# A change to a kernel

A Trainium2 kernel in raw Bass. Each change is traced through the code before it is run; then its result is given, and at the end why.

## The inputs

The reference program's inputs, by name, type and shape:

~~~text
x: float32 [4, 512, 512]
ctx_2048: float32 [4, 512, 512]
mask_BxS2_bk0: bool [4, 512]
L0_attn_in_proj_w: float32 [2320, 512]
L0_attn_out_proj_w: float32 [512, 1024]
L0_attn_D: float32 [16]
L0_attn_dt_bias: float32 [16]
L0_attn_A_log: float32 [16]
L0_attn_bnorm_w: float32 [128]
L0_attn_cnorm_w: float32 [128]
L0_attn_ln_w: float32 [512]
L0_attn_ln_b: float32 [512]
L0_ffn_W_r: float32 [512, 1]
L0_ffn_b_r: float32 [1]
L0_ffn_W1: float32 [512, 2048]
L0_ffn_b1: float32 [2048]
L0_ffn_W2: float32 [2048, 512]
L0_ffn_b2: float32 [512]
L0_ffn_position_ids: int32 [4, 1024]
L0_ffn_cache_position: int32 [1024]
L1_attn_weight_qkv: float32 [768, 512]
L1_attn_weight_proj: float32 [512, 512]
L1_ffn_w1: float32 [1408, 512]
L1_ffn_w2: float32 [512, 1408]
L1_ffn_w3: float32 [1408, 512]
~~~

## The kernel

This version passes the check below. Parts that the changes do not touch are left out, as marked.

~~~python
from contextlib import ExitStack
import numpy as np
import concourse.bass as bass
from concourse import mybir
F32 = mybir.dt.float32
F32R = mybir.dt.float32r
BF16 = mybir.dt.bfloat16
F8 = mybir.dt.float8e4
U32 = mybir.dt.uint32
U8 = mybir.dt.uint8
ALU = mybir.AluOpType
ACT = mybir.ActivationFunctionType
AX = mybir.AxisListType
SIZE = {F32: 4, F32R: 4, BF16: 2, U8: 1, F8: 1}
P = 128
BATCH, SEQ, D = 4, 512, 512
NT = BATCH * SEQ // P
TPB = SEQ // P
KD = D // P
EPS = 1e-5
DI, DS, NH, HD = 1024, 128, 16, 64
DPROJ = 2 * DI + 2 * DS + NH
HG = 4
NG = NH // HG
# ... lines 25 to 31 left out
QKV = AKV * AGS
SCALE = float(D) ** -0.5
ASCALE = float(AHD) ** -0.5
HID = 1408
KH = HID // P
ABS, QUARTERS = 8, 4
MAGIC = 1.5 * 2.0 ** 23
FP8_MAX = 448.0
HANDED_ON = {"squared": ("bc_squared", NT), "d_mean": ("bc_turned", NT), "e_mean": ("bcT_ready", NT),
             "f_mean": ("pair_done", NT), "e_centred": ("cb_ready", NT), "e_back": ("xs_ready", 2 * NT), "f_centred": ("sums_done", NT),
# ... lines 42 to 52 stand in the diff
    def __init__(self, engine, sig):
        self.engine, self.sig, self.seen = engine, sig, {}
    def wait_ge(self, name, count):
        if self.seen.get(name, 0) < count:
            self.engine.wait_ge(self.sig(name), count + HANDED_ON.get(name, (name, 0))[1])
            self.seen[name] = count
# ... lines 59 to 64 left out
class Banks:
    def __init__(self, banks, held):
        self.banks, self.held, self.now = banks, held, 0.0
        self.free = dict.fromkeys(range(len(banks)), 0.0)
        self.of, self.let_go = {}, {}
    def claim(self, w, key, name, count, longer=0):
        at = min(self.free, key=self.free.get)
        if at in self.let_go:
            w.wait_ge(*self.let_go[at])
        self.let_go[at] = (name, count)
        self.of[key] = self.banks[at]
        long, after = self.held[key[0]]
        self.now += long
        self.free[at] = self.now + after + longer
        return self.banks[at]
# ... lines 80 to 82 left out
        for at in some:
            del self.free[at]
class Region:
    def __init__(self, nc, start, end):
        self.nc, self.at, self.end = nc, start, end
    def room(self, shape, dt):
        size = SIZE[dt]
        for extent in shape[1:]:
            size *= extent
        return -(-size // 32) * 32
    def one(self, name, shape, dt=F32):
        at, self.at = self.at, self.at + self.room(shape, dt)
        assert self.at <= self.end, (name, self.at, self.end)
        return self.nc.alloc_sbuf_tensor_at(name, list(shape), dt, offset=at)
    def ring(self, name, count, shape, dt=F32):
        return [self.one(f"{name}_{n}", shape, dt) for n in range(count)]
def decoder_kernel(nc, x_in, ctx_in, ctxT_in, mask_in, win_in, wout_in, d_in, dtb_in, alog_in, bw_in, cw_in,
                   lnw_in, lnb_in, wr_in, br_in, w1_in, b1_in, w2_in, b2_in, wqkv_in, wproj_in,
                   f1_in, f2_in, f3_in, out):
    with ExitStack() as top:
        signals = {}
        def sig(name):
            name = HANDED_ON.get(name, (name, 0))[0]
            if name not in signals:
                signals[name] = top.enter_context(nc.semaphore(name))
# ... lines 108 to 114 stand in the diff
            "e": (3.5, 2), "g": (0.8, 2), "h": (0.8, 3), "down": (2.4, 2), "fq": (0.5, 2), "hT": (0.5, 3)})
        top_end = nc.sbuf_usable_end // 32 * 32
        fixed = Region(nc, -(-nc.sbuf_base // 32) * 32, top_end)
        x = fixed.ring("x", NT, [P, D])
        ident, ones = fixed.one("ident", [P, P]), fixed.one("ones", [P, 1])
        mhalf = fixed.one("mhalf", [P, 8])
        b_sum = fixed.one("b_sum", [P, NT])
        ph = Region(nc, fixed.at, top_end)
        win_hi, win_lo = (ph.one(n, [P, KD, DPROJ], F32R) for n in ("win_hi", "win_lo"))
        win_end = ph.at
        wout_hi, wout_lo = (ph.one(n, [P, DI // P, D], F32R) for n in ("wout_hi", "wout_lo"))
# ... lines 126 to 135 stand in the diff
        un = ph.one("un", [P, D])
        a_uT_hi, a_uT_lo = (ph.ring(n, 2, [P, KD, P], F32R) for n in ("a_uT_hi", "a_uT_lo"))
# ... lines 138 to 150 stand in the diff
        y = ph.ring("y", 2, [P, DI])
        land_at.append(ph.at)
        yT_hi, yT_lo = ph.one("yT_hi", [P, DI], F32R), ph.one("yT_lo", [P, DI], F32R)
        off = ph.one("off", [P, 512])
        state = ph.one("state", [P, DI])
        land = [Region(nc, at, top_end).one(f"land_{n}", [P, KD * 512]) for n, at in enumerate(land_at)]
# ... lines 157 to 166 left out
        def stats_by(g):
# ... lines 168 to 178 stand in the diff
            return land[lands[n]][:, 0:KD * todo[n][3]].rearrange("p (k n) -> p k n", k=KD)
        def heads(ap, a, b):
            return ap[:, a:b].unsqueeze(2).broadcast_to([P, b - a, HD])
# ... lines 182 to 189 stand in the diff
        rt = Region(nc, fixed.at, top_end)
        gathered_hi, gathered_lo = (rt.one(n, [P, KD, BATCH * SLOTS], F32R) for n in ("gathered_hi", "gathered_lo"))
        place_start = rt.at
        place = rt.ring("place", BATCH, [P, SEQ])
        route = rt.ring("route", BATCH, [P, 8, TPB])
        place_end = rt.at
        early = Region(nc, place_start, place_end)
# ... lines 197 to 220 left out
        ph = Region(nc, rt.at, qtmp_start)
        ctx_start = ph.at
        ctx = ph.ring("ctx", 2, [P, TPB, D])
        ctx_lo = Region(nc, ctx_start, ph.at).ring("ctx_lo", 2, [P, TPB, D], F32R)
        ctx_hi = ph.one("ctx_hi", [P, TPB, D], F32R)
# ... lines 226 to 231 left out
        before = ph.one("before", [P, P])
# ... lines 233 to 237 left out
        pT_hi, pT_lo = ph.ring("pT_hi", 2, [P, SEQ], F32R), ph.one("pT_lo", [P, SEQ], F32R)
# ... lines 239 to 246 left out
        ph = Region(nc, rt.at, qtmp_start)
# ... lines 248 to 293 left out
        at = spread("at", 1, [P, 3, BATCH * AH])[0]
# ... lines 295 to 339 left out
        def tensor_program(e):
# ... lines 341 to 347 left out
            def turn(bank, src, n, idn):
                for k in range(n):
                    made = e.transpose(bank[:, k * P:(k + 1) * P], src[:, k * P:(k + 1) * P], idn[:])
                return made
            def keep_busy(bank, count):
                for _ in range(count):
                    e.matmul(bank[:, 0:P], ident[:], ident[:], start=True, stop=True)
            def turn_un(i):
                bank = banks.claim(w, ("un", i), "un_scaled", i + 1)
                w.wait_ge("consts", 2)
                if i == 0:
                    keep_busy(bank, 14)
                w.wait_ge("u_ready", i + 1)
                turn(bank, un, KD, ident).then_inc(sig("u_turned"), 1)
            def project(i, n):
# ... lines 363 to 368 left out
                w.wait_ge("win_lo", n + 1)
                w.wait_ge("uT_lo", i + 1)
                hi, lo = a_uT_hi[i % 2], a_uT_lo[i % 2]
                product(bank[:, 0:b - a], [pair for k in range(KD) for pair in thrice(
                    hi[:, k, :], lo[:, k, :], win_hi[:, k, a:b], win_lo[:, k, a:b])]).then_inc(sig("projected"), 1)
            def turn_bc(m):
                bank = banks.claim(w, ("bcT", m), "bcT_ready", m + 1)
                w.wait_ge("bc_scaled", m + 1)
                for n in range(2):
                    made = e.transpose(bank[:, n * P:(n + 1) * P], bc_half(m, n)[:], ident[:])
                made.then_inc(sig("bc_turned"), 1)
# ... lines 380 to 412 stand in the diff
                oi, _ = order_of(m)
                bank = banks.claim(w, ("off", m, n), "off_scaled", 2 * oi + n + 1)
                w.wait_ge("bcT_ready", m + 1)
                w.wait_ge("state_ready", 2 * oi + 2)
                e.matmul(bank[:], cT[:], state[:, n * 512:(n + 1) * 512], start=True, stop=True).then_inc(
# ... lines 418 to 447 left out
            def turn_u(i):
                bank = banks.claim(w, ("u", i), "uT_hi", NT + i + 1)
                w.wait_ge("u_ready", NT + i + 1)
                turn(bank, b_u[i % 2], KD, ident).then_inc(sig("u_turned"), 1)
# ... lines 452 to 460 left out
            project(0, 0)
# ... lines 462 to 470 stand in the diff
                if new:
                    project(i, 0)
                if i == 2:
                    state_product(0)
# ... lines 475 to 496 stand in the diff
                if mix:
# ... lines 498 to 505 stand in the diff
                if mix:
                    off_product(m, 1)
                    y_product(m, 1)
# ... lines 509 to 523 left out
            def recall(i):
# ... lines 525 to 529 left out
                for k in range(TPB):
                    w.wait_ge("ctx_lo", 2 * b + k // 2 + 1)
                    cols = slice(k * P, (k + 1) * P)
# ... lines 533 to 806 left out
        def vector_program(e):
# ... lines 808 to 836 left out
            def low_uT(i):
                w.wait_ge("uT_hi", i + 1)
                e.tensor_tensor(a_uT_lo[i % 2][:].rearrange("p k n -> p (k n)"), un[:],
                                a_uT_hi[i % 2][:].bitcast(F32).rearrange("p k n -> p (k n)"),
                                ALU.subtract).then_inc(sig("uT_lo"), 1)
            def low_piece(n):
                w.wait_ge("win_hi", n + 1)
                hi, lo, _, _ = todo[n]
                e.tensor_tensor(lo, piece_view(n), hi.bitcast(F32), ALU.subtract).then_inc(sig("win_lo"), 1)
            def dt_raw(i):
                bank = banks.of["proj0", i, 0]
# ... lines 848 to 854 stand in the diff
                bank = banks.of["proj0", i, 0]
                w.wait_ge("bc_rms", 2 * i + 2)
                for n in range(2):
                    made = e.tensor_scalar(bc_half(i, n)[:], bank[:, n * DS:(n + 1) * DS],
                                           sq[i % 2][:, 2 + n:3 + n], None, ALU.mult)
                made.then_inc(sig("bc_scaled"), 1)
            def turned_bc(m):
# ... lines 862 to 865 left out
# ... lines 866 to 892 stand in the diff
                w.wait_ge("cb_ready", m + 1)
                e.scalar_tensor_tensor(out=wgt[q][:], in0=wgt[q][:], scalar=1.0,
                                       in1=cb[:].unsqueeze(1).broadcast_to([P, HG, P]), op0=ALU.min,
                                       op1=ALU.mult).then_inc(sig("w_ready"), 1)
            def scale_off(m, n):
                if m % TPB == 0:
                    return
                oi, _ = order_of(m)
                half = NH // 2
# ... lines 902 to 905 left out
                e.tensor_tensor(by_head(off[:]), by_head(banks.of["off", m, n][:]),
                                heads(ex[m % 2][:, 0, :], n * half, (n + 1) * half), ALU.mult).then_inc(
                    sig("off_scaled"), 1)
            def gate_y(m, n):
                cols = slice(n * 512, (n + 1) * 512)
# ... lines 911 to 915 left out
                part = y[m % 2][:, cols]
# ... lines 917 to 919 left out
                e.tensor_tensor(part, part, zs[m % 2][:, cols], ALU.mult).then_inc(sig("y_gated"), 1)
            def gate_z(i, n):
                part = zs[i % 2][:, n * 512:(n + 1) * 512]
# ... lines 923 to 934 left out
            def add_state(m):
# ... lines 936 to 939 left out
                for n in range(2):
                    bank, part = banks.of["state", m, n], state[:, n * 512:(n + 1) * 512]
# ... lines 942 to 949 left out
            def low_yT(k, n):
                cols = slice(n * 512, (n + 1) * 512)
# ... lines 952 to 959 left out
            def memory_limits(n):
# ... lines 961 to 963 left out
                flat = wq[:, b].rearrange("p k n -> p (k n)")
# ... lines 965 to 974 left out
# ... lines 975 to 1004 stand in the diff
                if 2 < i < NT - 1:
                    normal(i + 1)
                if mix and i > 1:
                    turned_bc(m)
                if i == 2:
                    add_state(0)
                if i == 2:
# ... lines 1012 to 1043 left out
                if mix:
                    gate_y(m, 0)
                if new:
# ... lines 1047 to 1054 stand in the diff
                    a_stats((i + 3) // TPB + 1)
                if new:
                    gate_z(i, 1)
                if i == 1:
# ... lines 1059 to 1073 stand in the diff
                    add_mixed(k)
                if mix and i not in (1, NT - 1):
# ... lines 1076 to 1146 left out
                e.tensor_scalar(wc, wc, br[:], None, ALU.add).then_inc(sig("weighed"), 1)
# ... lines 1148 to 1185 left out
                e.tensor_tensor(gathered_lo[:, :, slots], banks.of["rows", b][:].rearrange("p (k s) -> p k s", k=KD),
                                gathered_hi[:, :, slots].bitcast(F32), ALU.subtract).then_inc(sig("gathered_lo"), 1)
# ... lines 1188 to 1206 left out
                e.tensor_scalar(inv, inv, FP8_MAX, None, ALU.mult).then_inc(sig("scale_step"), 1)
# ... lines 1208 to 1541 left out
        def scalar_program(e):
# ... lines 1543 to 1546 left out
            def scale_x(i):
# ... lines 1548 to 1550 left out
                e.activation(x[i][:], x[i][:], ACT.Identity, bias=a_rs[b % 2][:, 4, c:c + 1],
                             scale=a_rs[b % 2][:, 3, c:c + 1]).then_inc(sig("x_scaled"), 1)
            def high_uT(i):
# ... lines 1554 to 1556 left out
                e.activation(a_uT_hi[i % 2][:].rearrange("p k n -> p (k n)"), un[:], ACT.Copy).then_inc(sig("uT_hi"), 1)
            def square_bc(i):
# ... lines 1559 to 1564 left out
                for n in range(2):
                    made = e.activation(bc_half(i, n)[:], bank[:, n * DS:(n + 1) * DS], ACT.Square,
                                        accum_out=sq[i % 2][:, n:n + 1])
# ... lines 1568 to 1574 stand in the diff
                w.wait_ge("dt_log", 3 * i + 2)
                e.activation(lg, lg, ACT.Ln, bias=1.0).then_inc(sig("dt_log"), 1)
            def keep_xs(i, n):
                w.wait_ge("projected", 5 * i + 2 + n)
                if i >= 2:
                    w.wait_ge("y_done", 2 * (i - 2) + 2)
                    w.wait_ge("y_skip", i - 1)
                    w.wait_ge("state_done", 2 * state_count(i - 2))
                e.activation(xs[i % 2][:, n * 512:(n + 1) * 512], banks.of["proj_x", i, 1 + n][:], ACT.Copy).then_inc(
                    sig("xs_ready"), 1)
            def tanh_z(i, n):
                w.wait_ge("projected", 5 * i + 4 + n)
                if i >= 2:
                    w.wait_ge("y_gated", 2 * (i - 2) + 2)
                e.activation(zs[i % 2][:, n * 512:(n + 1) * 512], banks.of["proj_z", i, 3 + n][:], ACT.Tanh,
                             scale=0.5).then_inc(sig("z_tanh"), 1)
            def exp_sums(m):
                w.wait_ge("sums_done", m + 1)
# ... lines 1593 to 1626 stand in the diff
                    w.wait_ge("out_done", k)
                else:
                    w.wait_ge("win_lo", NP)
                e.activation(yT_hi[:, n * 512:(n + 1) * 512], banks.of["yT", k, n][:], ACT.Copy).then_inc(
# ... lines 1631 to 1651 left out
            def keep_uT(i):
# ... lines 1653 to 1655 left out
                e.activation(b_uT[i % 2][:], banks.of["u", i][:], ACT.Copy).then_inc(sig("uT_hi"), 1)
# ... lines 1657 to 1663 left out
            e.activation(nega[:], nega[:], ACT.Exp).then_inc(sig("nega_exp"), 1)
            log_dt(0)
# ... lines 1666 to 1676 stand in the diff
                m, k = i - 1, i - 2
                new, mix, old = i < NT, m < NT, 0 <= k
                if mix:
                    exp_sums(m)
                if i + 1 < NT:
                    scale_x(i + 1)
                if i == 1:
                    high_piece(5)
                if mix:
                    exp_decay(m, 0)
                if i == 1:
                    exp_decay(0, 1)
                if new:
                    square_bc(i)
                    log_dt(i)
                if i == 1:
                    high_piece(6)
                if mix and i > 1:
                    exp_decay(m, 1)
                if i + 1 < NT:
                    high_uT(i + 1)
                if new:
                    keep_xs(i, 0)
                    keep_xs(i, 1)
                if old:
# ... lines 1702 to 1716 stand in the diff
# ... lines 1717 to 1720 left out
                if i == NT + 1:
                    keep_uT(1)
# ... lines 1723 to 1729 stand in the diff
# ... lines 1730 to 1732 left out
                e.activation(u3[b % 2][:, c, :], x[i][:], ACT.Identity, bias=route[b][:, 0, c:c + 1],
                             scale=route[b][:, 1, c:c + 1]).then_inc(sig("v_ready"), 1)
# ... lines 1735 to 2035 left out
        def gpsimd_program(e):
            w = Waits(e, sig)
            def diagonal(ap, start, op, pattern, slope, fill, name, n):
                e.memset(ap, start).then_inc(sig(name), 1)
                w.wait_ge(name, n + 1)
                e.affine_select(out=ap, in_=ap, compare_op=op, fill=fill, base=0, pattern=[[pattern, P]],
                                channel_multiplier=slope).then_inc(sig(name), 1)
            def stat_rows(g):
                b, first, end = groups[g]
# ... lines 2045 to 2054 left out
                e.tensor_scalar(tmp, var, 1.0 + EPS, EPS * EPS, ALU.mult, ALU.add).then_inc(sig("stat_step"), 1)
                w.wait_ge("stat_step", stats_by(g) - 1)
                e.tensor_tensor(rr, tmp, half, ALU.pow).then_inc(sig("stat_step"), 1)
            def more_stats(g):
# ... lines 2059 to 2061 left out
                e.tensor_scalar(tmp, var, EPS, 1.0, ALU.add, ALU.mult).then_inc(sig("stat_step"), 1)
                w.wait_ge("stat_step", n + 3)
                e.tensor_tensor(r1, tmp, half, ALU.pow).then_inc(sig("stat_step"), 1)
                w.wait_ge("stat_step", n + 4)
                e.tensor_scalar(gain, r1, 1.0, 1.0, ALU.add, ALU.mult).then_inc(sig("stat_step"), 1)
                e.tensor_tensor(tmp, mean, r1, ALU.mult).then_inc(sig("stat_step"), 1)
                w.wait_ge("stat_step", n + 6)
                e.tensor_scalar(shift, tmp, -1.0, 1.0, ALU.mult, ALU.mult).then_inc(sig("stat_step"), 1)
            def root_bc(i):
                s = sq[i % 2]
                w.wait_ge("bc_squared", i + 1)
                e.tensor_scalar(s[:, 0:2], s[:, 0:2], 1.0 / DS, EPS, ALU.mult, ALU.add).then_inc(sig("bc_rms"), 1)
                w.wait_ge("bc_rms", 2 * i + 1)
# ... lines 2075 to 2128 stand in the diff
                    w.wait_ge("y_turned", 2 * (m - 2) + 2)
                else:
                    w.wait_ge("win_lo", 6)
                w.wait_ge("small_loaded", 48)
                e.tensor_tensor(by_head(y[m % 2][:]), by_head(xs[m % 2][:]), heads(dvec, 0, NH), ALU.mult).then_inc(
                    sig("y_skip"), 1)
            def add_off(m, n):
# ... lines 2136 to 2138 left out
                cols = slice(n * 512, (n + 1) * 512)
# ... lines 2140 to 2181 left out
            def hide_masked(n):
# ... lines 2183 to 2188 left out
                e.tensor_scalar(hidden[b][:], masks[b][:], -1.0, 1e30, ALU.add, ALU.mult).then_inc(
                    sig("hidden"), 1)
            diagonal(ident[:], 0.0, ALU.not_equal, -1, 1, 1.0, "consts", 0)
            e.memset(ones[:], 1.0).then_inc(sig("consts"), 1)
            e.memset(mhalf[:], -0.5).then_inc(sig("consts"), 1)
            diagonal(upto[:], 1.0, ALU.is_ge, 1, -1, 0.0, "consts", 4)
# ... lines 2195 to 2202 stand in the diff
            more_stats(0)
            more_stats(1)
            for i in range(1, NT + 2):
                m = i - 1
                new, mix = i < NT, m < NT
                if new:
# ... lines 2209 to 2211 left out
                if new:
# ... lines 2213 to 2215 left out
                if i > 2 and i + 2 < NT and (i + 2) % TPB == 0:
                    stats((i + 2) // TPB + 1)
# ... lines 2218 to 2224 stand in the diff
                if mix:
# ... lines 2226 to 2240 left out
            def keep_factors(n):
# ... lines 2242 to 2244 left out
                shift, scale, acc = (route[b][:, k, :] for k in (0, 1, 5))
# ... lines 2246 to 2254 left out
            def by_block(b, n, scale):
                part = wq[:, b].rearrange("p k n -> p (k n)")[:, n * 2 * SEQ:(n + 1) * 2 * SEQ]
# ... lines 2257 to 2262 left out
                e.tensor_tensor(view, view, scale, ALU.mult).then_inc(sig("q_step"), 1)
# ... lines 2264 to 2267 left out
                e.tensor_tensor(half_memory(b, n), half_memory(b, n), qtmp[:], ALU.add).then_inc(sig("q_step"), 1)
# ... lines 2269 to 2275 left out
                e.tensor_tensor(view, view, scale, ALU.mult).then_inc(sig("q_step"), 1)
# ... lines 2277 to 2428 left out
        def sync_program(e):
            w = Waits(e, sig)
            def load_x(b):
                for i in range(max(1, b * TPB), (b + 1) * TPB):
                    e.dma_start(x[i][:], x_in[i]).then_inc(sig(f"x_loaded_{b}"), 16)
            def load_piece(n):
# ... lines 2435 to 2440 stand in the diff
                else:
                    w.wait_ge("x_mixed", NT)
                if b == BATCH - 1:
                    w.wait_ge("ctx_lo", 2)
# ... lines 2445 to 2449 left out
                e.dma_start(masks[b][:], mask_in[b:b + 1, :].broadcast_to([P, SEQ])).then_inc(
# ... lines 2451 to 2460 left out
            def load_stage(n, half):
                cols = slice(half * KD * HID // 2, (half + 1) * KD * HID // 2)
# ... lines 2463 to 2477 left out
            for dst, src in ((dtb, dtb_in), (nega, alog_in)):
                e.dma_start(dst[:], src.broadcast_to([P, NH])).then_inc(sig("x_first"), 16)
            load_piece(4)
            e.dma_start(dvec[:], d_in.broadcast_to([P, NH])).then_inc(sig("small_loaded"), 16)
            for dst, src in ((bw, bw_in), (cw, cw_in)):
# ... lines 2483 to 2491 stand in the diff
            e.dma_start(br[:], br_in.broadcast_to([P, 1])).then_inc(sig("small_loaded"), 16)
            load_memory(1)
            e.dma_start(b1[:], b1_in).then_inc(sig("small_loaded"), 16)
            e.dma_start(b2[:], b2_in.broadcast_to([P, D])).then_inc(sig("small_loaded"), 16)
# ... lines 2496 to 2588 left out
~~~

## The check

Each version is built for the chip and then run in the instruction-level simulator with its race detector on. The run must end, and the outputs must be finite and agree with the reference within bounds. A version can fail by a data race, a semaphore race, a deadlock, NaN or inf, wrong values, a read of memory that it has not written, or a refusal by the build. The simulator fills memory that was never written with NaN and refuses most reads of bytes that still belong to an earlier tile.

## Change 1, to the kernel above

~~~diff
--- before.py
+++ after.py
@@ -42,11 +42,10 @@
              "f_scale": ("ex_ready", NT), "f_rounded": ("y_skip", NT), "h_scale": ("x_scaled", NT),
              "oT_lo": ("z_ready", 2 * NT), "wproj_hi": ("yT_hi", 2 * NT), "wproj_lo": ("yT_lo", 2 * NT),
              "h_rounded": ("out_done", NT), "h_gain": ("bc_scaled", NT), "v_ready": ("y_done", 2 * NT),
-             "q_step": ("y_gated", 2 * NT), "u_mean": ("cum_shaped", 2 * NT), "v_mean": ("y_added", 2 * NT),
+             "q_step": ("y_gated", 2 * NT), "v_mean": ("y_added", 2 * NT),
              "tops_made": ("z_tanh", 2 * NT), "limits_made": ("dt_log", 3 * NT), "limits_turned": ("bc_rms", 2 * NT),
-             "scale_step": ("cum_done", NT), "weighed": ("cum_hi", NT), "picked": ("cum_lo", NT),
-             "pT_lo": ("decay_exp", 4 * NT), "ctx_hi": ("decay_summed", 4 * NT), "ctx_lo": ("w_ready", 4 * NT),
-             "early_up": ("far_rows", 17), "early_h": ("xs_weighted", 3 * BATCH), "early_h_lo": ("cum_spread", 4 * NT)}
+             "scale_step": ("cum_done", NT), "weighed": ("cum_kept", NT), "picked": ("neg_cum", NT),
+             "pT_lo": ("decay_exp", 4 * NT), "ctx_lo": ("w_ready", 4 * NT), "early_h": ("xs_weighted", 3 * BATCH)}
 def behind(n, lags):
     return [n - lag if 0 <= n - lag < NT else None for lag in range(lags)]
 class Waits:
@@ -108,7 +107,7 @@
             return signals[name]
         banks = Banks([top.enter_context(nc.psum_tensor(f"bank{i}", [P, 512], F32)) for i in range(8)], {
             "un": (0.5, 4.5), "proj0": (1.5, 7), "proj_x": (2.8, 2), "proj_z": (2.8, 3), "bcT": (0.3, 2.5),
-            "sums": (0.6, 2), "cum": (0.2, 2), "pair": (0.3, 2), "decay": (0.6, 2.5), "off": (0.9, 3), "y": (1.8, 3), "state": (0.9, 3),
+            "sums": (0.6, 2), "cum": (0.3, 2), "pair": (0.3, 2), "off": (0.9, 3), "y": (1.8, 3), "state": (0.9, 3),
             "yT": (0.5, 7.5), "out": (5.5, 2), "u": (0.5, 2.5), "scores": (3.5, 3), "p": (0.5, 3), "read": (2.6, 3),
             "row": (0.6, 2), "pos": (0.5, 2), "rows": (5, 3), "place": (0.5, 2), "acc": (0, 0), "early": (2.1, 20), "up": (2.8, 2),
             "scatter": (0.9, 2), "du": (0.5, 3), "qkv": (2.1, 2), "o": (0.5, 2), "attended": (3.5, 2), "eu": (0.5, 2), "limits": (0.3, 12), "total": (0.3, 5), "busy": (1, 0),
@@ -126,10 +125,7 @@
         lnw, lnb = ph.one("lnw", [P, KD]), ph.one("lnb", [P, KD])
         bw, cw, bcw = (ph.one(n, [P, 1]) for n in ("bw", "cw", "bcw"))
         dvec, dtb, nega = (ph.one(n, [P, NH]) for n in ("dvec", "dtb", "nega"))
-        upto_start = ph.at
         upto, beyond = ph.one("upto", [P, P]), ph.one("beyond", [P, P])
-        upto_r = Region(nc, upto_start, ph.at).one("upto_r", [P, P], F32R)
-        eye_h, band, signs = ph.one("eye_h", [P, NH // 2]), ph.one("band", [P, 2 * DS // NH]), ph.one("signs", [P, 2])
         a_st = ph.one("a_st", [P, TPB, 6])
         a_mv = ph.ring("a_mv", 2, [P, TPB, 2])
         a_rs = ph.ring("a_rs", 2, [P, 6, TPB])
@@ -138,13 +134,13 @@
         bs, cs = ph.ring("bs", 2, [P, DS]), ph.one("cs", [P, DS])
         sq = ph.ring("sq", 2, [P, 4])
         dt = ph.ring("dt", 2, [P, 3, NH])
-        cum = ph.one("cum", [P, P], F32R)
-        cum_s = ph.ring("cum_s", 2, [P, P], F32R)
+        cum, neg = ph.one("cum", [NH, P]), ph.ring("neg", 2, [P, NH])
+        cum_rows = nc.dram_tensor("cum_rows", (NT, NH * P), F32)
         cb, cT = ph.one("cb", [P, P]), ph.one("cT", [P, P])
         xs, zs = ph.ring("xs", 2, [P, DI]), ph.ring("zs", 2, [P, DI])
         ex = ph.ring("ex", 2, [P, 3, NH])
         land_at = [ph.at]
-        cum_h = ph.ring("cum_h", NG, [P, HG, P], F32R)
+        cum_all = ph.one("cum_all", [P, NH, P])
         land_at.append(ph.at)
         wgt = ph.ring("wgt", NG, [P, HG, P])
         land_at.append(ph.at)
@@ -168,11 +164,6 @@
             return 2 * g + 2 if g < 2 else 7 * g + 2
         def more_by(g):
             return 5 * g + 9 if g < 2 else 7 * g + 7
-        far_rows, head_rows = (slice(P // 2, P // 2 + 3), slice(0, 3)), (slice(0, P // 2), slice(P // 2, P))
-        def decay_rows(q):
-            return slice(0, P if q // 2 else P // 2 + 3)
-        def by_half(ap):
-            return ap.rearrange("p (g v k s h) -> p s g v k h", g=2, v=2, k=2, s=2)
         def bc_half(i, n):
             return cs if n else bs[i % 2]
         def piece_view(n):
@@ -182,8 +173,7 @@
         def by_head(ap):
             return ap.rearrange("p (h d) -> p h d", d=HD)
         def sums_of(m):
-            c = m % TPB
-            return range(0 if c else 1, 2 if c < TPB - 1 else 1)
+            return range(2 if m % TPB < TPB - 1 else 1)
         def order_of(m):
             b, c = divmod(m, TPB)
             return 3 * b + c - 1, 3 * b + c
@@ -380,33 +370,22 @@
             def sums(m):
                 bank = banks.claim(w, ("sums", m), "ex_ready", m + 1)
                 w.wait_ge("consts", 8)
-                w.wait_ge("mixer_consts", 1)
-                w.wait_ge("dt_step", 7 * m + 4)
+                w.wait_ge("dt_step", 4 * m + 4)
                 logs = dt[m % 2][:, 2, :]
                 for n in sums_of(m):
-                    made = e.matmul(bank[:, n * NH:(n + 1) * NH], (upto_r[:].bitcast(F32), beyond[:])[n], logs, start=True,
-                                    stop=True)
+                    made = e.matmul(bank[:, n * NH:(n + 1) * NH], (upto, beyond)[n][:], logs, start=True, stop=True)
                 made.then_inc(sig("sums_done"), 1)
             def running(i):
-                bank = banks.claim(w, ("cum", i), "cum_lo", i + 1)
-                w.wait_ge("mixer_consts", 1)
-                w.wait_ge("dt_step", 7 * i + 7)
-                e.matmul(bank[:, 0:P], cum[:], upto_r[:], start=True, stop=True).then_inc(sig("cum_done"), 1)
+                bank = banks.claim(w, ("cum", i), "cum_kept", i + 1)
+                w.wait_ge("consts", 8)
+                w.wait_ge("dt_step", 4 * i + 4)
+                e.matmul(bank[0:NH, 0:P], dt[i % 2][:, 2, :], upto[:], start=True, stop=True).then_inc(sig("cum_done"), 1)
             def pair(m):
                 bank = banks.claim(w, ("pair", m), "cb_ready", m + 1)
                 if m == 1:
                     keep_busy(bank, 8)
                 w.wait_ge("bcT_ready", m + 1)
                 e.matmul(bank[:, 0:P], cb[:], cT[:], start=True, stop=True).then_inc(sig("pair_done"), 1)
-            def decay(m, q):
-                G = NG * m + q
-                bank = banks.claim(w, ("decay", G), "decay_exp", G + 1)
-                w.wait_ge("far_rows", 17)
-                w.wait_ge("cum_shaped", 2 * m + 2)
-                w.wait_ge("cum_spread", G + 1)
-                rows = decay_rows(q)
-                e.matmul(bank[:], cum_s[q // 2][rows, :], cum_h[q][rows].rearrange("p a b -> p (a b)"), start=True,
-                         stop=True).then_inc(sig("decay_summed"), 1)
             def off_product(m, n):
                 if m % TPB == 0:
                     return
@@ -462,9 +441,9 @@
             project(0, 1)
             project(0, 2)
             project(0, 3)
+            running(0)
             turn_un(1)
             project(0, 4)
-            running(0)
             for i in range(1, NT + 2):
                 m, k = i - 1, i - 2
                 new, mix, old = i < NT, m < NT, 0 <= k
@@ -475,22 +454,16 @@
                 if mix:
                     turn_bc(m)
                     sums(m)
-                    decay(m, 0)
                 if i + 1 < NT:
                     turn_un(i + 1)
-                if mix and new:
-                    pair(m)
                 if old:
                     turn_y(k, 0)
                 if mix:
-                    decay(m, 1)
-                if mix and not new:
                     pair(m)
                 if new:
                     project(i, 1)
                     project(i, 2)
                 if mix:
-                    decay(m, 2)
                     off_product(m, 0)
                 if old:
                     turn_y(k, 1)
@@ -498,8 +471,6 @@
                     y_product(m, 0)
                 if new:
                     project(i, 3)
-                if mix:
-                    decay(m, 3)
                 if new:
                     running(i)
                     project(i, 4)
@@ -848,7 +819,7 @@
                 w.wait_ge("x_first", 48)
                 w.wait_ge("bc_squared", i + 1)
                 if i:
-                    w.wait_ge("dt_step", 7 * i)
+                    w.wait_ge("dt_step", 4 * i)
                 e.tensor_tensor(dt[i % 2][:, 0, :], bank[:, 2 * DS:2 * DS + NH], dtb[:], ALU.add).then_inc(
                     sig("dt_step"), 1)
             def scale_bc(i):
@@ -866,27 +837,12 @@
                 if m:
                     w.wait_ge("off_done", 2 * (order_of(m - 1)[0] + 1))
                 e.tensor_copy(cb[:], bank[:, 0:P])
-                w.wait_ge("mixer_consts", 4)
+                w.wait_ge("mixer_consts", 1)
                 e.tensor_scalar(cT[:], bank[:, P:2 * P], bcw[:], None, ALU.mult).then_inc(sig("bcT_ready"), 1)
             def mask_pair(m):
-                w.wait_ge("mixer_consts", 1)
+                w.wait_ge("consts", 8)
                 w.wait_ge("pair_done", m + 1)
-                e.tensor_tensor(cb[:], banks.of["pair", m][:, 0:P], upto_r[:].bitcast(F32), ALU.mult).then_inc(sig("cb_ready"), 1)
-            def low_cum(i):
-                w.wait_ge("cum_hi", i + 1)
-                for first in (P // 4, 3 * P // 4):
-                    rows = slice(first, first + P // 4)
-                    made = e.tensor_tensor(cum[rows, :], banks.of["cum", i][rows, 0:P], cum[rows, :].bitcast(F32),
-                                           ALU.subtract)
-                made.then_inc(sig("cum_lo"), 1)
-            def spread_cum(i, q):
-                rows, first = head_rows[q // 2], q % 2 * HG
-                w.wait_ge("cum_shaped", 2 * i + 2)
-                if i:
-                    w.wait_ge("decay_summed", NG * (i - 1) + q + 1)
-                e.tensor_tensor(cum_h[q][rows], cum[rows, :].bitcast(F32).unsqueeze(1).broadcast_to([P // 2, HG, P]),
-                                eye_h[rows, first:first + HG].unsqueeze(2).broadcast_to([P // 2, HG, P]),
-                                ALU.mult).then_inc(sig("cum_spread"), 1)
+                e.tensor_tensor(cb[:], banks.of["pair", m][:, 0:P], upto[:], ALU.mult).then_inc(sig("cb_ready"), 1)
             def weigh_pair(m, q):
                 G = NG * m + q
                 w.wait_ge("decay_exp", G + 1)
@@ -975,30 +931,17 @@
             a_stats(1)
             dt_raw(0)
             low_piece(3)
-            w.wait_ge("consts", 8)
-            e.tensor_copy(upto_r[:], upto[:]).then_inc(sig("mixer_consts"), 1)
-            e.tensor_reduce(eye_h[:], ident[:].rearrange("p (b h) -> p h b", h=NH // 2), AX.X, ALU.add)
-            e.tensor_reduce(band[:], ident[:].rearrange("p (b h) -> p b h", h=NH // 2), AX.X, ALU.add).then_inc(
-                sig("mixer_consts"), 1)
-            w.wait_ge("mixer_consts", 2)
-            e.tensor_reduce(signs[:], band[:].rearrange("p (b s) -> p s b", s=2), AX.X, ALU.add).then_inc(
-                sig("mixer_consts"), 1)
             normal(1)
             low_piece(4)
             scale_bc(0)
             scale_un(1)
             gate_z(0, 0)
             low_uT(1)
-            low_cum(0)
             gate_z(0, 1)
             w.wait_ge("small_loaded", 48)
             e.tensor_tensor(bcw[:], bw[:], cw[:], ALU.mult).then_inc(sig("mixer_consts"), 1)
-            spread_cum(0, 0)
             normal(2)
-            spread_cum(0, 1)
             turned_bc(0)
-            spread_cum(0, 2)
-            spread_cum(0, 3)
             for i in range(1, NT + 2):
                 m, k = i - 1, i - 2
                 new, mix, old = i < NT, m < NT, 0 <= k
@@ -1047,8 +990,6 @@
                     gate_z(i, 0)
                 if mix and new:
                     weigh_pair(m, 3)
-                if new:
-                    low_cum(i)
                 if old:
                     low_yT(k, 1)
                 if i > 1 and i + 3 < NT and (i + 3) % TPB == 0:
@@ -1059,15 +1000,9 @@
                     normal(3)
                 if mix:
                     scale_off(m, 1)
-                if new:
-                    spread_cum(i, 0)
-                    spread_cum(i, 1)
                 if mix:
                     gate_y(m, 1)
                     decay_state(m)
-                if new:
-                    spread_cum(i, 2)
-                    spread_cum(i, 3)
                 if i == NT + 1:
                     memory_limits(0)
                 if old and i != NT - 1:
@@ -1568,7 +1503,7 @@
                 made.then_inc(sig("bc_squared"), 1)
             def log_dt(i):
                 raw, lg = dt[i % 2][:, 0, :], dt[i % 2][:, 1, :]
-                w.wait_ge("dt_step", 7 * i + 1)
+                w.wait_ge("dt_step", 4 * i + 1)
                 e.activation(lg, raw, ACT.Abs).then_inc(sig("dt_log"), 1)
                 w.wait_ge("dt_log", 3 * i + 1)
                 e.activation(lg, lg, ACT.Exp, scale=-1.0).then_inc(sig("dt_log"), 1)
@@ -1593,34 +1528,29 @@
                 if m >= 2:
                     w.wait_ge("off_scaled", 2 * off_count(m - 2))
                     w.wait_ge("xs_weighted", state_count(m - 2))
-                cols = slice(sums_of(m)[0] * NH, (sums_of(m)[-1] + 1) * NH)
+                if m >= 2:
+                    w.wait_ge("decay_exp", NG * (m - 1))
+                e.activation(neg[m % 2][:], banks.of["sums", m][:, 0:NH], ACT.Copy, scale=-1.0).then_inc(
+                    sig("neg_cum"), 1)
+                cols = slice(0, (sums_of(m)[-1] + 1) * NH)
                 e.activation(ex[m % 2][:].rearrange("p a h -> p (a h)")[:, cols], banks.of["sums", m][:, cols],
                              ACT.Exp).then_inc(sig("ex_ready"), 1)
-            def high_cum(i):
+            def keep_cum(i):
                 w.wait_ge("cum_done", i + 1)
-                e.activation(cum[:], banks.of["cum", i][:, 0:P], ACT.Copy).then_inc(sig("cum_hi"), 1)
-            def shape_cum(i):
-                w.wait_ge("mixer_consts", 3)
-                w.wait_ge("far_rows", 17)
-                w.wait_ge("cum_lo", i + 1)
                 if i:
-                    w.wait_ge("decay_summed", NG * i)
-                for g, rows in enumerate(head_rows):
-                    made = e.activation(cum_s[g][rows, :], cum[rows, :].bitcast(F32), ACT.Identity,
-                                        bias=signs[rows, 0:1], scale=signs[rows, 1:2])
-                made.then_inc(sig("cum_shaped"), 1)
-                w.wait_ge("cum_shaped", 2 * i + 1)
-                e.activation(cum[:], cum[:].bitcast(F32), ACT.Identity, bias=signs[:, 1:2],
-                             scale=signs[:, 0:1]).then_inc(sig("cum_shaped"), 1)
+                    w.wait_ge("cum_out", 16 * i)
+                e.activation(cum[:], banks.of["cum", i][0:NH, 0:P], ACT.Copy).then_inc(sig("cum_kept"), 1)
             def exp_decay(m, q):
-                G = NG * m + q
                 if m:
                     w.wait_ge("y_done", 2 * (m - 1) + q // 2 + 1)
                 else:
                     w.wait_ge("win_lo", 5)
-                w.wait_ge("decay_summed", G + 1)
-                e.activation(wgt[q][:].rearrange("p a b -> p (a b)"), banks.of["decay", G][:], ACT.Exp).then_inc(
-                    sig("decay_exp"), 1)
+                w.wait_ge("neg_cum", m + 1)
+                w.wait_ge("cum_spread", 16 * (m + 1))
+                for j in range(HG):
+                    h = q * HG + j
+                    made = e.activation(wgt[q][:, j, :], cum_all[:, h, :], ACT.Exp, bias=neg[m % 2][:, h:h + 1])
+                made.then_inc(sig("decay_exp"), 1)
             def high_yT(k, n):
                 w.wait_ge("y_turned", 2 * k + n + 1)
                 if k:
@@ -1666,11 +1596,10 @@
             high_piece(4)
             keep_xs(0, 0)
             keep_xs(0, 1)
+            keep_cum(0)
             tanh_z(0, 0)
             high_uT(1)
             tanh_z(0, 1)
-            high_cum(0)
-            shape_cum(0)
             scale_x(0)
             scale_x(1)
             for i in range(1, NT + 2):
@@ -1702,15 +1631,15 @@
                     high_yT(k, 0)
                 if mix:
                     exp_decay(m, 2)
+                if mix:
+                    exp_decay(m, 3)
                 if new:
                     tanh_z(i, 0)
                 if i == NT:
                     square_u(0)
                     square_u(1)
-                if mix:
-                    exp_decay(m, 3)
                 if new:
-                    high_cum(i)
+                    keep_cum(i)
                 if old:
                     high_yT(k, 1)
                 if i == NT:
@@ -1723,7 +1652,6 @@
                     normal_u(2)
                     keep_uT(2)
                 if new:
-                    shape_cum(i)
                     tanh_z(i, 1)
             def normal_v(i):
                 b, c = divmod(i, TPB)
@@ -2075,54 +2003,16 @@
                 e.tensor_tensor(s[:, 2:4], s[:, 0:2], mhalf[:, 0:2], ALU.pow).then_inc(sig("bc_rms"), 1)
             def decay_logs(i):
                 raw, lg, logs = (dt[i % 2][:, n, :] for n in range(3))
-                plus, minus = (by_half(cum[:])[:, n] for n in range(2))
-                twice = logs.rearrange("p (g h) -> p g h", g=2).unsqueeze(2).broadcast_to([P, 2, 2, NH // 2])
                 w.wait_ge("dt_log", 3 * i + 3)
-                if i:
-                    w.wait_ge("cum_spread", NG * i)
                 if i >= 2:
                     w.wait_ge("sums_done", i - 1)
+                    w.wait_ge("cum_done", i - 1)
                 e.tensor_scalar(logs, raw, 0.0, -1.0, ALU.max, ALU.mult).then_inc(sig("dt_step"), 1)
-                w.wait_ge("dt_step", 7 * i + 2)
+                w.wait_ge("dt_step", 4 * i + 2)
                 e.tensor_tensor(logs, logs, lg, ALU.subtract).then_inc(sig("dt_step"), 1)
                 w.wait_ge("nega_exp", 1)
-                w.wait_ge("dt_step", 7 * i + 3)
+                w.wait_ge("dt_step", 4 * i + 3)
                 e.tensor_tensor(logs, logs, nega[:], ALU.mult).then_inc(sig("dt_step"), 1)
-                w.wait_ge("dt_step", 7 * i + 4)
-                e.tensor_copy(plus[:, :, :, 0, :], twice).then_inc(sig("dt_step"), 1)
-                w.wait_ge("dt_step", 7 * i + 5)
-                e.tensor_tensor(plus[:, :, :, 1, :], twice, plus[:, :, :, 0, :].bitcast(F32), ALU.subtract).then_inc(
-                    sig("dt_step"), 1)
-                w.wait_ge("dt_step", 7 * i + 6)
-                both = cum[:].rearrange("p (a s h) -> p s a h", s=2, h=NH // 2)
-                e.tensor_scalar(both[:, 1], both[:, 0].bitcast(F32), -1.0, 1.0, ALU.mult, ALU.mult).then_inc(
-                    sig("dt_step"), 1)
-            def hide_before():
-                n = 0
-                w.wait_ge("stat_step", stats_by(0))
-                for g, rows in enumerate(far_rows):
-                    for part, start, fill in ((off[rows, 0:P], 1.0, 0.0), (off[rows, P:2 * P], 0.0, -2.0 ** 100)):
-                        e.memset(part, start).then_inc(sig("far_rows"), 1)
-                        w.wait_ge("far_rows", n + 1)
-                        e.affine_select(out=part, in_=part, compare_op=ALU.is_ge, fill=fill, base=-(P // 4),
-                                        pattern=[[1, P]], channel_multiplier=-(P // 4)).then_inc(sig("far_rows"), 1)
-                        w.wait_ge("far_rows", n + 2)
-                        n += 2
-                e.memset(cum_s[1][0:P // 2].bitcast(F32), 0.0).then_inc(sig("far_rows"), 1)
-                w.wait_ge("far_rows", 9)
-                for g, rows in enumerate(far_rows):
-                    e.tensor_copy(cum_s[g][rows, :], off[rows, 0:P]).then_inc(sig("far_rows"), 1)
-                    w.wait_ge("far_rows", 10 + g)
-            def hide_columns():
-                w.wait_ge("win_lo", 1)
-                for n, q in enumerate((2, 3)):
-                    e.memset(cum_h[q][0:P // 2].bitcast(F32), 0.0).then_inc(sig("far_rows"), 1)
-                    w.wait_ge("far_rows", 12 + n)
-                for q in range(NG):
-                    rows = far_rows[q // 2]
-                    e.tensor_copy(cum_h[q][rows], off[rows, P:2 * P].unsqueeze(1).broadcast_to([3, HG, P])).then_inc(
-                        sig("far_rows"), 1)
-                    w.wait_ge("far_rows", 14 + q)
             def skip_y(m):
                 w.wait_ge("xs_ready", 2 * m + 2)
                 if m >= 2:
@@ -2195,8 +2085,6 @@
             diagonal(beyond[:], 1.0, ALU.is_gt, -1, 1, 0.0, "consts", 6)
             w.wait_ge("consts", 8)
             stats(0)
-            hide_before()
-            hide_columns()
             stats(1)
             root_bc(0)
             decay_logs(0)
@@ -2218,7 +2106,6 @@
                     more_stats((i + 2) // TPB + 1)
                 if i == NT:
                     w.wait_ge("projected", len(cuts) * NT)
-                    w.wait_ge("cum_shaped", 2 * NT)
                     mean_u(0)
                     mean_u(1)
                     hide_masked(0)
@@ -2435,6 +2322,16 @@
                 if rounds[n]:
                     w.wait_ge("win_lo", lands[:n].index(lands[n]) + 1)
                 e.dma_start(piece_view(n), todo[n][2]).then_inc(sig(f"land_{lands[n]}"), 16)
+            def spread_cum(i):
+                w.wait_ge("cum_kept", i + 1)
+                e.dma_start(cum_rows.ap()[i].rearrange("(h n) -> h n", n=P), cum[:]).then_inc(sig("cum_out"), 16)
+                w.wait_ge("cum_out", 16 * (i + 1))
+                if i:
+                    w.wait_ge("decay_exp", NG * i)
+                else:
+                    w.wait_ge("win_lo", 1)
+                e.dma_start(cum_all[:].rearrange("p h n -> p (h n)"), cum_rows.ap()[i:i + 1, :].broadcast_to(
+                    [P, NH * P])).then_inc(sig("cum_spread"), 16)
             def load_memory(b):
                 if b < in_win:
                     w.wait_ge("projected", len(cuts) * NT)
@@ -2483,9 +2380,10 @@
                 e.dma_start(dst[:], src).then_inc(sig("small_loaded"), 16)
             load_piece(5)
             load_piece(6)
-            load_x(1)
-            load_x(2)
-            load_x(3)
+            for i in range(NT):
+                spread_cum(i)
+                if i < BATCH - 1:
+                    load_x(i + 1)
             load_memory(0)
             w.wait_ge("x_mixed", NT)
             e.dma_start(wr[:], wr_in.broadcast_to([P, D])).then_inc(sig("small_loaded"), 16)
~~~

### Trace

1. Hunks in order.
- HANDED_ON: `u_mean`, `ctx_hi`, `early_up` and `early_h_lo` get their own semaphores. `weighed` moves to `cum_kept`, `picked` to `neg_cum`.
- Banks: `decay` goes, `cum` becomes (0.3, 2).
- SBUF: `upto_r`, `eye_h`, `band`, `signs` and `cum_s` go; `cum` becomes [16, 128]; `neg` (2 × [128, 16]) and DRAM `cum_rows` are new; `cum_all` replaces `cum_h`.
- `sums_of` always includes 0.
- Tensor: `decay` goes; `running` is one fp32 matmul; `pair` moves after `turn_y(k, 0)`; `running(0)` is earlier.
- Vector: cum splitting and derived constants go; `mixer_consts` ends at 1.
- Scalar: `neg` copy, `keep_cum`, new `exp_decay`.
- GpSimd: `dt_step` counts 4 per chunk; hiding rows go.
- Sync: `spread_cum` round trip, `load_x` interleaved with it.

2. Space. `cum_h` held 4 × 4 × 128 × 4 = 8192 bytes and `cum_all` holds 16 × 128 × 4 = 8192. `neg` adds 128, while `cum_s` frees 1024 and the small constants 128 more. The layout shrinks by 1024, so no space question arises. A `land` needs 4 × 512 × 4 = 8192, exactly the `cum_all` slot, so the next landing still starts at `wgt`.

3. Meaning. `upto` is 1 where column ≥ row. `running` gives out[h, t] = sum over s of logs[s, h] · upto[s, t], shape [16, 128]: the running sum by head. `sums` with n = 0 gives the same sum as [t, h]. `neg` is its negative by partition. `exp_decay` then forms exp(cum[h, t] − cum[s, h]) in `wgt[q][:, j, :]`, h = 4q + j, with s on the partition. For q = 3, j = 3, h = 15. The mask has t ≥ s, matching `cb * upto`. The values agree.

4. Could masked entries overflow and become NaN? For t < s the exponent is positive and the far rows no longer hide it, so Exp may reach inf. `weigh_pair` takes `op0=ALU.min` with 1.0 before `op1=ALU.mult` by `cb`, whose masked part is 0. That gives min(inf, 1) · 0 = 0. No inf passes beyond `wgt`, unless the check objects to an intermediate inf; the inputs that decide its size are not printed.

5. `dt_step`: one from `dt_raw`, three from `decay_logs`, so 4i+1 to 4i+4. `log_dt` waits 4i+1; `running` and `sums` wait 4i+4; `dt_raw(i)` waits 4i. For i = 2, `decay_logs` rewrites `dt[0]` slot 2 after `sums_done` 1 and `cum_done` 1, which are the two readers for chunk 0. For i = 15 it waits 14, covering chunk 13. Closed.

6. `cum` has one buffer. `keep_cum(i)` waits `cum_done` i+1 and `cum_out` 16i. For i = 1 it waits 16: the DMA that read chunk 0 is complete. For i = 15 it waits 240. Store i is issued only after `cum_kept` i+1, so no two `cum_out` DMAs are in flight together and partial increments cannot satisfy a wait.

7. DRAM round trip. The Trainium skill (DMA: Bandwidth & Descriptors) says that queue order does not order a DMA that reads what another wrote, and that the full completion count does. `w.wait_ge("cum_out", 16 * (i + 1))` stands between the two. Store is [16, 128] to 2048 contiguous elements; load is [1, 2048] broadcast to [128, 2048]. Shapes match, and only the source repeats.

8. `cum_all` reuse. Load i waits `decay_exp` 4i, all four groups of chunk i−1; load 15 waits 60. `exp_decay(m)` waits `cum_spread` 16(m+1), and load m+1 cannot start before those reads complete, so 16 per load is exact. For i = 0 the bytes belong to `land_0`. Guards elsewhere are `win_lo` 5 for `wgt`, 6 for `y` and 7 for `yT_hi`, consistent with landings 0, 1, 2, 3, 1, 2, 3; `land_0` holds only piece 0. The wait for `win_lo` 1 closes it, the count the removed `hide_columns` used too.

9. `neg` and `ex`. `neg[m % 2]` is rewritten after `decay_exp` 4(m−1), which includes chunk m−2. The read waits `neg_cum` m+1, covering the same-engine hazard. For c = 0, `ex` slot 0 is now also written, but `scale_off` returns there. The `sums` bank is released by `ex_ready` on the second ScalarE read, behind the first on the strict FIFO queue.

10. Start-up deadlock? Sync issues pieces 5 and 6 first; by step 8 they need `win_lo` 3 and 4, both produced before the vector loop. `running(0)` needs `dt_step` 4, from `log_dt(0)` and `decay_logs(0)`, both earlier than any wait on cum. `keep_cum(0)` precedes `high_uT(1)`, while `running(0)` precedes `turn_un(1)`: no cycle. Banks for un, the four early projections, `cum`, un(1) and the last projection are eight first claims, with no release waits if line 460's neighbourhood holds only `turn_un(0)`.

11. First loop claims: the frees are about 5, 9, 6.8, 9.6, 13.4, 12.7, 15.7 and 17. `project(1, 0)` takes bank 0, `turn_bc(0)` bank 2, `sums(0)` bank 1, `turn_un(2)` bank 3, `pair(0)` bank 5 after `cum_kept` 1. Those printed releases are already issued upstream. Later bank choices depend partly on omitted claims.

12. Middle trip, i = 8, m = 7, k = 6. `exp_decay(7, ·)` needs load 7, which needs `cum_kept` 8, made at the end of trip 7, and `decay_exp` 28, also trip 7. `keep_cum(8)` follows `exp_decay(7, 3)` and `tanh_z(8, 0)`; TensorE reaches `running(8)` after `y_product(7, 0)`, fed by groups already issued. `pair(7)` waits behind `turn_y(6, 0)`, whose y was gated in trip 7. No cycle is visible. At i = 16 there is no `running`; load 15 was enabled in trip 15.

13. Does sync starve x? `load_x(1)` follows load 0, `load_x(2)` load 1 (needing `decay_exp` 4, trip 1), `load_x(3)` load 2 (trip 2). Statistics for batches 2 and 3 are asked at i = 5 and 9. `load_memory(0)` after load 15 needed `projected` 80 anyway.

14. Semaphores handed on. `cum_kept` and `neg_cum` both end at 16 = NT, `decay_exp` at 64, `cum_done` at 16. The removed `cum_shaped` wait before `mean_u` guarded the shared semaphore; `u_mean` is now separate. The semaphore total rises by two (four own, three new, five removed); the base is not printed.

15. Constants. `mask_pair`, `sums` and `running` wait `consts` 8: 2 + 1 + 1 + 2 + 2. `turned_bc` waits `mixer_consts` 1, the single bcw increment. The fp32 matmul has both operands F32; GpSimd touches no PSUM in the new lines. A scale on Copy and a [P, 1] bias on Exp fit the ScalarE form.

16. Later overlays of `cum_all`, `cum` and `neg` behind `x_mixed` are ordered through y, `w_ready`, `decay_exp` and `cum_spread`. Weighing: no fault is found. The riskiest access is the broadcast load into the single `cum_all`, closed by `w.wait_ge("decay_exp", NG * i)` with the `cum_out` wait. Residual risk lies in the intermediate inf and in unseen bank claims. The version is expected to pass.

Verdict before the run: it passes the check (chance of passing: 85 in 100).

### Result

The version produced NaN or inf.

~~~text
NonfiniteError: dt.float32@cum_all_111_set+128:[[2048, 128], [1, 128]]_acted has 4 nonfinite elements, 0.0244140625%
~~~

## Trying a fix

Step 4's intermediate inf: offset 128 with pattern [[2048, 128], [1, 128]] is `cum_all[:, 1, :]`, head 1's `ACT.Exp` input; 4 of 16384 results is 0.0244140625%. The exponent must be bounded before Exp, since `ALU.min` in `weigh_pair` comes too late.

~~~diff
--- before.py
+++ after.py
@@ -45,5 +45,5 @@
              "q_step": ("y_gated", 2 * NT), "v_mean": ("y_added", 2 * NT),
              "tops_made": ("z_tanh", 2 * NT), "limits_made": ("dt_log", 3 * NT), "limits_turned": ("bc_rms", 2 * NT),
-             "scale_step": ("cum_done", NT), "weighed": ("cum_kept", NT), "picked": ("neg_cum", NT),
+             "scale_step": ("cum_done", NT), "weighed": ("cum_kept", NT), "picked": ("neg_cum", (NG + 1) * NT),
              "pT_lo": ("decay_exp", 4 * NT), "ctx_lo": ("w_ready", 4 * NT), "early_h": ("xs_weighted", 3 * BATCH)}
 def behind(n, lags):
@@ -1546,10 +1546,13 @@
                 else:
                     w.wait_ge("win_lo", 5)
-                w.wait_ge("neg_cum", m + 1)
+                w.wait_ge("neg_cum", (NG + 1) * m + 1)
                 w.wait_ge("cum_spread", 16 * (m + 1))
                 for j in range(HG):
                     h = q * HG + j
-                    made = e.activation(wgt[q][:, j, :], cum_all[:, h, :], ACT.Exp, bias=neg[m % 2][:, h:h + 1])
-                made.then_inc(sig("decay_exp"), 1)
+                    made = e.activation(wgt[q][:, j, :], cum_all[:, h, :], ACT.Abs, bias=neg[m % 2][:, h:h + 1])
+                made.then_inc(sig("neg_cum"), 1)
+                w.wait_ge("neg_cum", (NG + 1) * m + q + 2)
+                flat = wgt[q][:].rearrange("p a b -> p (a b)")
+                e.activation(flat, flat, ACT.Exp, scale=-1.0).then_inc(sig("decay_exp"), 1)
             def high_yT(k, n):
                 w.wait_ge("y_turned", 2 * k + n + 1)
~~~

Logs are never positive, so for t ≥ s the difference equals minus its absolute value, up to rounding; for t < s Exp now stays at most 1 and the mask zeroes it. `neg_cum` counts 5 per chunk in ScalarE order, and the wait covers the in-place read. `picked` starts at 80, with no added semaphore or space. Faults in later phases or in omitted users of `neg_cum` may still show. Chance of passing: 84 in 100.

The patched version passed the check.

The pass confirms the cause: with Abs and `scale=-1.0`, Exp gets no positive argument, masked or not. The patched version was not run on a chip. It cures the overflow and keeps the broadcast, giving up the single pass: each group's Exp now waits for its four Abs calls. `op0=ALU.min` with 1.0 in `weigh_pair` looks redundant now.

## Why change 1 failed

Finiteness is asked of each activation's own result, even where a later `op0=ALU.min` tames it; that comes from the check and the message.

The earlier kernel added `-2.0 ** 100` for masked pairs (t < s) that cross a boundary of 32 positions, so only pairs inside one block kept a positive exponent. The change deleted `hide_before` and `hide_columns`, which left the whole masked triangle (t < s) open to overflow.

On a chip (not run), an inf or huge value meets min with 1.0 and then a masked zero, so by the code's arithmetic only the checker objects.

The trace in hindsight. Step 4 reached the place and left it open: it worked out `min(inf, 1) · 0 = 0`, then added "unless the check objects to an intermediate inf". The check as stated lists NaN or inf as a failure, and the trace assumed that only values passing beyond `wgt` matter.

The step also said that the inputs deciding the size are not printed. That is so, but the diff gave strong evidence of it: it deletes a mask with fill `-2.0 ** 100`, two helper functions and the extra operand rows. With the minimum already present beside them, those rows change no final value, so they had to serve the finiteness of the Exp result. Step 16 then named the broadcast load as the riskiest access and ranked the inf as residual.

The recounts of the space, `dt_step`, the first bank claims and the semaphore total in steps 2, 5, 11 and 14 hold.

To carry over. When a change removes a bound applied before an Exp and relies on a minimum or mask after it, bound the largest exponent over the whole tile, masked entries included, because this check inspects the activation's own output.
